# A change to a kernel

A Trainium2 kernel in raw Bass. Each change is traced through the code before it is run; then its result is given, and at the end why.

## The inputs

The reference program's inputs, by name, type and shape:

~~~text
x: float32 [8, 1024, 640]
ctx_2048: float32 [8, 64, 1024]
fside_Bx4x4_0: float32 [8, 4, 4]
L0_xattn_w_q: float32 [640, 640]
L0_xattn_w_k: float32 [1024, 640]
L0_xattn_w_v: float32 [1024, 640]
L0_xattn_w_k_ip: float32 [1024, 640]
L0_xattn_w_v_ip: float32 [1024, 640]
L0_xattn_w_out: float32 [640, 640]
L0_xattn_b_out: float32 [640]
~~~

## The kernel

This version passes the check below. Parts that the changes do not touch are left out, as marked.

~~~python
from contextlib import ExitStack
import concourse.bass as bass
from concourse import mybir
F32 = mybir.dt.float32
F32R = mybir.dt.float32r
ACT = mybir.ActivationFunctionType
ALU = mybir.AluOpType
AX = mybir.AxisListType
P = 128
HEADS, DH = 20, 32
NIP = 8
BOXES = 4
NEG = -10000.0
GRID = 32
GQ = 512
GT = GQ // P
RING = 4
LOADS = 6
def attention_kernel(nc, xT_dram, textT, ipT, bbox, w_q, w_k, w_v, w_k_ip, w_v_ip, w_out, b_out, grid_x, grid_y, outT):
    B, D, S = xT_dram.shape
    C, TT = textT.shape
    TI = ipT.shape[1]
    NTEXT = TT // B
    KEYS = NTEXT + NIP
    KD, KC = D // P, C // P
    GPB = S // GQ
    NG = B * GPB
    TPB = S // P
    HPT = P // DH
    PAIRS = HEADS // 2
    HP = P // 2
    CW = HPT * KEYS
    SW = HEADS * KEYS
    UNITS = GT * SW // 512
    HALF = D // 2
    PB = 2 * NTEXT
    NPB = B // 2
    SCALE = float(DH) ** -0.5
    x_half = xT_dram.rearrange("b (k p) (h q) -> h b p k q", p=P, q=GQ)
    out_half = outT.rearrange("b (m p) (h q) -> h b m p q", p=P, q=GQ)
    k_scratch = nc.dram_tensor("k_scratch", (P, B, KD * KEYS), F32).ap()
    v_scratch = nc.dram_tensor("v_scratch", (B, KEYS, D), F32).ap()
    whole = ExitStack()
    with whole:
        def sb(name, shape, dt=F32, stack=whole):
            return stack.enter_context(nc.sbuf_tensor(name, shape, dt))
        def sem(name):
            return whole.enter_context(nc.semaphore(name))
        bank = [whole.enter_context(nc.psum_tensor(f"bank{i}", [P, 512], F32)) for i in range(8)]
# ... lines 50 to 64 left out
        l_bank = bank[6:8]
        def wait(eng, s, value):
            if not (isinstance(value, int) and value <= 0):
                eng.wait_ge(s, value)
        def three(dst, a_hi, a_lo, b_hi, b_lo, first, last):
            nc.tensor.matmul(dst, a_hi, b_hi, start=first, stop=False)
            nc.tensor.matmul(dst, a_hi, b_lo, start=False, stop=False)
            return nc.tensor.matmul(dst, a_lo, b_hi, start=False, stop=last)
        def x_tile(t, k):
            return t[:, k * GQ:(k + 1) * GQ]
        def x_hi_part(act, g, u, k):
            nc.scalar.activation(x_tile(xT_hi, k), xin[:, u, k, :], ACT.Copy).then_inc(xT_hi_done, 1)
        def x_lo_part(dve, g, u, k):
            dve.wait_ge(xT_hi_done, KD * g + k + 1)
            nc.vector.tensor_tensor(x_tile(xT_lo, k), xin[:, u, k, :], x_tile(xT_hi, k).bitcast(F32), ALU.subtract).then_inc(xT_lo_done, 1)
        def q_steps(pe, g, m, k0=0, k1=KD):
            cols = slice(m * P, (m + 1) * P)
            for k in range(k0, k1):
                if m == 0:
                    pe.wait_ge(xT_lo_done, KD * g + k + 1)
                ins = three(l_bank[(m + 1) % 2][:], wq_hi[:, k, cols], wq_lo[:, k, cols], x_tile(xT_hi, k), x_tile(xT_lo, k), k == 0, k == KD - 1)
            if k1 == KD:
                ins.then_inc(q_ready, 1)
        def q_hi_part(act, g, m):
            act.wait_ge(q_ready, KD * g + m + 1)
            nc.scalar.activation(qT_hi[:, m, :], l_bank[(m + 1) % 2][:], ACT.Copy).then_inc(q_hi_done, 1)
        def q_lo_part(dve, g, m):
            dve.wait_ge(q_hi_done, KD * g + m + 1)
            nc.vector.tensor_tensor(qT_lo[:, m, :], l_bank[(m + 1) % 2][:], qT_hi[:, m, :].bitcast(F32), ALU.subtract).then_inc(q_lo_done, 1)
        def k_head(t, j):
            return t[j * DH:(j + 1) * DH, :, j, :]
        def k_hi_part(act, b):
            act.wait_ge(k_raw_loaded, 16 * (b + 1))
            for j in range(HPT):
                nc.scalar.activation(k_head(k_hi, j), k_raw[j * DH:(j + 1) * DH, :, :], ACT.Copy).then_inc(k_hi_built, 1)
        def k_lo_part(dve, b):
            for j in range(HPT):
                dve.wait_ge(k_hi_built, HPT * b + j + 1)
                nc.vector.tensor_tensor(k_head(k_lo, j), k_raw[j * DH:(j + 1) * DH, :, :], k_head(k_hi, j).bitcast(F32), ALU.subtract).then_inc(k_built, 1)
        def load_k(sp, b):
            sp.dma_start(k_raw[:].rearrange("p m k -> p (m k)"), k_scratch[:, b, :]).then_inc(k_raw_loaded, 16)
        setup = ExitStack()
        with setup:
# ... lines 108 to 124 left out
            def stream(name, k, ring=True):
                ring_place.append(len([r for r in ring_place if r is not None]) if ring else None)
                chunks.append((name, k))
# ... lines 128 to 140 left out
            def slot(name, k):
                return ring_place[chunks.index((name, k))] % RING
# ... lines 143 to 158 left out
            mask_step, v_stored, k_stored = sem("mask_step"), sem("v_stored"), sem("k_stored")
            def wait_lo(eng, name, k):
                c = chunks.index((name, k))
                eng.wait_ge(w_lo_done[c % 2], c // 2 + 1)
            REST = D - 512
            IP_BANKS = ((1, 0, 512), (7, 512, 512 + 2 * REST), (0, 512 + 2 * REST, 2 * D))
            with nc.Block() as block:
                @block.sync
                def _(sp):
                    def load_chunk(c):
                        if c >= LOADS:
                            wait_lo(sp, *chunks[c - LOADS])
                        name, k = chunks[c]
                        sp.dma_start(w_raw[:, c % LOADS, :], weights[name][k * P:(k + 1) * P, :]).then_inc(w_loaded[c % LOADS], 16)
                    for k in range(KC):
                        if k >= RING:
                            sp.wait_ge(ctx_lo_done, k - RING + 1)
                        sp.dma_start(ctx_raw[:, k % RING, 0:TT], textT[k * P:(k + 1) * P, :]).then_inc(ctx_loaded[k % RING], 16)
                        sp.dma_start(ctx_raw[:, k % RING, TT:TT + TI], ipT[k * P:(k + 1) * P, :]).then_inc(ctx_loaded[k % RING], 16)
                        load_chunk(k)
                        if k == RING - 1:
                            sp.dma_start(bias[:], b_out).then_inc(small_loaded, 16)
                            sp.dma_start(boxes[:].rearrange("p n f -> p (n f)"),
                                         bbox.rearrange("(o b) m f -> o (b m f)", o=1).broadcast_to([P, B * BOXES * 4])).then_inc(small_loaded, 16)
                            sp.dma_start(gx[:], grid_x).then_inc(small_loaded, 16)
                            sp.dma_start(gy[:], grid_y).then_inc(small_loaded, 16)
                    for c in range(KC, KC + LOADS + RING - 1):
                        load_chunk(c)
                    v_pairs = v_scratch.rearrange("(i j) k d -> j k i d", j=2)
                    sp.wait_ge(v_text_act, NPB)
                    sp.wait_ge(v_text_dve, NPB)
                    for j in range(2):
                        sp.dma_start(v_pairs[j, 0:NTEXT, :, :], v_text[j * NTEXT:(j + 1) * NTEXT, :, :]).then_inc(v_stored, 16)
                    for c in range(KC + LOADS + RING - 1, len(chunks)):
                        load_chunk(c)
                    sp.wait_ge(k_ipT_act, 1)
                    sp.wait_ge(k_text_act, (KD + 1) // 2)
                    sp.wait_ge(k_text_dve, KD // 2)
                    sp.dma_start(k_scratch.rearrange("p b n -> p (b n)"), k_all[:].rearrange("p b m k -> p (b m k)")).then_inc(k_stored, 16)
                    sp.wait_ge(ip_added, 3)
                    for b in range(B):
                        sp.dma_start(v_scratch[b, NTEXT:KEYS, :], v_ip[b * NIP:(b + 1) * NIP, :]).then_inc(v_stored, 16)
                    sp.wait_ge(k_stored, 16)
                    load_k(sp, 0)
                    sp.wait_ge(v_stored, 16 * (2 + B))
                @block.gpsimd
                def _(pool):
                    nc.gpsimd.memset(ident[:], 0.0).then_inc(ident_zeroed, 1)
                    pool.wait_ge(ident_zeroed, 1)
                    nc.gpsimd.affine_select(out=ident[:], in_=ident[:], compare_op=ALU.not_equal, fill=1.0, base=0,
                                            pattern=[[-1, P]], channel_multiplier=1).then_inc(ident_made, 1)
                    for buf in (k_hi, k_lo):
                        nc.gpsimd.memset(buf[:].rearrange("p m j k -> p (m j k)").bitcast(F32), 0.0).then_inc(k_zeroed, 1)
                    for c in range(1, len(chunks), 2):
                        hi, lo = split_dst(c)
                        pool.wait_ge(w_hi_done, c + 1)
                        nc.gpsimd.tensor_tensor(lo, w_raw[:, c % LOADS, :], hi.bitcast(F32), ALU.subtract).then_inc(w_lo_done[1], 1)
                @block.scalar
                def _(act):
                    def round_chunk(c):
                        act.wait_ge(w_loaded[c % LOADS], 16 * (c // LOADS + 1))
                        r = ring_place[c]
                        if r is not None and r >= RING:
                            r -= RING
                            if r < KC - 1:
                                act.wait_ge(w_used, r + 1)
                            elif r == KC - 1:
                                act.wait_ge(v_text_ready, 2 * NPB)
                            else:
                                k, of_ip = divmod(r - KC, 3)
                                act.wait_ge(w_used, KC - 1 + 3 * k + (3 if of_ip else 1))
                        nc.scalar.activation(split_dst(c)[0], w_raw[:, c % LOADS, :], ACT.Copy).then_inc(w_hi_done, 1)
                    for k in range(KC):
                        act.wait_ge(ctx_loaded[k % RING], 32 * (k // RING + 1))
                        nc.scalar.activation(ctxT_hi[:, k, :], ctx_raw[:, k % RING, 0:TT], ACT.Copy)
                        nc.scalar.activation(ipT_parts[:, k, 0, :], ctx_raw[:, k % RING, TT:TT + TI], ACT.Copy).then_inc(ctx_hi_done, 1)
                        round_chunk(k)
                    for c in range(KC, KC + RING - 1):
                        round_chunk(c)
                    act.dma_start(xin[:, 0, :, :], x_half[0, 0]).then_inc(x_loaded[0], 16)
                    for i in range(NPB):
                        act.wait_ge(v_text_ready, 2 * i + 1)
                        nc.scalar.activation(v_text[:, i, 0:HALF], bank[2 * i][0:PB, 0:HALF], ACT.Copy).then_inc(v_text_act, 1)
                    for c in range(KC + RING - 1, WO0):
                        round_chunk(c)
                        if chunks[c][0] == "q":
                            if chunks[c][1] == 0:
                                act.wait_ge(x_loaded[0], 16)
                            x_hi_part(act, 0, 0, chunks[c][1])
                    for n, (i, c0, c1) in enumerate(IP_BANKS):
                        act.wait_ge(ip_ready, n + 1)
                        nc.scalar.activation(ip_part[:, c0:c1], bank[i][TI:P, 0:c1 - c0], ACT.Copy).then_inc(ip_moved, 1)
                    for m in reversed(range(0, KD, 2)):
                        act.wait_ge(k_text_ready, KD)
                        nc.scalar.activation(k_all[:, :, m, 0:NTEXT], bank[2 + m][:, 0:TT].rearrange("p (b k) -> p b k", b=B),
                                             ACT.Copy, scale=SCALE).then_inc(k_text_act, 1)
                    act.wait_ge(k_ipT_ready, 1)
                    nc.scalar.activation(k_all[:, :, :, NTEXT:KEYS].rearrange("p b m k -> p m b k"),
                                         bank[1][:, 0:KD * TI].rearrange("p (m b k) -> p m b k", b=B, k=NIP), ACT.Copy, scale=SCALE).then_inc(k_ipT_act, 1)
                    act.dma_start(xin[:, 1, :, :], x_half[1, 0]).then_inc(x_loaded[1], 16)
                    for m in range(KD):
                        round_chunk(WO0 + m)
                        if m < KD - 1:
                            q_hi_part(act, 0, m)
                        if m == KD - 3:
                            act.wait_ge(k_zeroed, 2)
                            k_hi_part(act, 0)
                @block.vector
                def _(dve):
                    def lo_chunk(c):
                        if c % 2 == 0:
                            hi, lo = split_dst(c)
                            dve.wait_ge(w_hi_done, c + 1)
                            nc.vector.tensor_tensor(lo, w_raw[:, c % LOADS, :], hi.bitcast(F32), ALU.subtract).then_inc(w_lo_done[0], 1)
                    def make_mask():
                        steps = [0]
                        def step(ins):
                            ins.then_inc(mask_step, 1)
                            steps[0] += 1
                            dve.wait_ge(mask_step, steps[0])
                        def edge(f, cols=None):
                            e = boxes[:, :, f]
                            return e if cols is None else e.unsqueeze(2).broadcast_to([P, B * BOXES, cols])
# ... lines 282 to 297 left out
                    for k in range(KC):
                        dve.wait_ge(ctx_hi_done, k + 1)
                        nc.vector.tensor_tensor(ctxT_lo[:, k, :], ctx_raw[:, k % RING, 0:TT], ctxT_hi[:, k, :].bitcast(F32), ALU.subtract)
                        nc.vector.tensor_tensor(ipT_parts[:, k, 1, :], ctx_raw[:, k % RING, TT:TT + TI], ipT_parts[:, k, 0, :].bitcast(F32), ALU.subtract).then_inc(ctx_lo_done, 1)
                        lo_chunk(k)
                        if k == RING:
# ... lines 304 to 306 left out
                    for i in range(NPB):
                        dve.wait_ge(v_text_ready, 2 * i + 2)
                        nc.vector.tensor_copy(v_text[:, i, HALF:D], bank[2 * i + 1][0:PB, 0:HALF]).then_inc(v_text_dve, 1)
                    for c in range(KC + RING - 1, WO0):
                        lo_chunk(c)
                        if chunks[c][0] == "q":
                            x_lo_part(dve, 0, 0, chunks[c][1])
                    for n, (i, c0, c1) in enumerate(IP_BANKS):
                        dve.wait_ge(ip_moved, n + 1)
                        if i == 7:
                            nc.vector.tensor_tensor(v_ip[:, 512:D], bank[i][0:TI, 0:REST], ip_part[:, c0:c0 + REST], ALU.add)
                            nc.vector.tensor_tensor(k_ip[:, 512:D], bank[i][0:TI, REST:2 * REST], ip_part[:, c0 + REST:c1], ALU.add).then_inc(ip_added, 1)
                        else:
                            nc.vector.tensor_tensor((k_ip if i else v_ip)[:, 0:512], bank[i][0:TI, 0:512], ip_part[:, c0:c1], ALU.add).then_inc(ip_added, 1)
                    for m in range(1, KD, 2):
                        dve.wait_ge(k_text_ready, m + 1)
                        nc.vector.tensor_scalar(k_all[:, :, m, 0:NTEXT], bank[2 + m][:, 0:TT].rearrange("p (b k) -> p b k", b=B),
                                                SCALE, None, ALU.mult).then_inc(k_text_dve, 1)
                    for m in range(KD):
                        lo_chunk(WO0 + m)
# ... lines 327 to 331 left out
                def _(pe):
                    for k in range(KC):
# ... lines 334 to 336 left out
                        for n in range(2 * NPB):
# ... lines 338 to 340 left out
                            if k == KC - 1:
                                ins.then_inc(v_text_ready, 1)
                        if k < KC - 1:
                            ins.then_inc(w_used, 1)
                    def text_keys(k, tiles):
                        wait_lo(pe, "k", k)
                        s = slot("k", k)
                        for m in tiles:
                            if k == 0:
                                pe.wait_ge(v_text_dve if m % 2 else v_text_act, (2 + m) // 2 + 1)
                            rows = slice(m * P, (m + 1) * P)
                            ins = three(bank[2 + m][:, 0:TT], w_hi[:, s, rows], w_lo[:, s, rows], ctxT_hi[:, k, :], ctxT_lo[:, k, :], k == 0, k == KC - 1)
                            if k == KC - 1:
                                ins.then_inc(k_text_ready, 1)
                        if k < KC - 1:
                            ins.then_inc(w_used, 1)
                    def ip_keys_values(k):
                        wait_lo(pe, "v_ip", k)
# ... lines 359 to 361 left out
                        for i, c0, c1 in IP_BANKS:
                            if k == 0:
                                pe.wait_ge(v_text_dve if i % 2 else v_text_act, i // 2 + 1)
                            for part in (w_hi, w_lo):
                                if i == 7:
# ... lines 367 to 371 left out
                            if k == KC - 1:
                                ins.then_inc(ip_ready, 1)
                        if k < KC - 1:
                            ins.then_inc(w_used, 2)
                    for k in range(KC - 1):
                        text_keys(k, range(KD))
# ... lines 378 to 383 left out
                    for m in range(KD):
                        ins = nc.tensor.transpose(bank[1][:, m * TI:(m + 1) * TI], k_ip[:, m * P:(m + 1) * P], ident[0:TI, 0:TI])
                    ins.then_inc(k_ipT_ready, 1)
                    for m in range(KD):
                        if m == 0:
# ... lines 389 to 403 left out
        top, total, inv = sb("top", [P, GT, 2, HEADS]), sb("total", [P, GT, 2, HEADS]), sb("inv", [P, GT, 2, HEADS])
        s_bank, t_bank, v_bank = bank[0:4], bank[2:4], bank[4:6]
        v_raw_loaded, v_zeroed, v_hi_built, v_built = (sem(n) for n in ("v_raw_loaded", "v_zeroed", "v_hi_built", "v_built"))
        score_ready, pT_ready, pv_ready, out_ready = (sem(n) for n in ("score_ready", "pT_ready", "pv_ready", "out_ready"))
        score_copied, exp_done, res_done, pT_hi_done, pv_moved, oT_hi_done = (
            sem(n) for n in ("score_copied", "exp_done", "res_done", "pT_hi_done", "pv_moved", "oT_hi_done"))
        max_done, sum_done, inv_done, pT_lo_done, pv_added, out_done = (
            sem(n) for n in ("max_done", "sum_done", "inv_done", "pT_lo_done", "pv_added", "out_done"))
        mask_added, max_subbed, prob_done, oT_lo_done = (sem(n) for n in ("mask_added", "max_subbed", "prob_done", "oT_lo_done"))
        stored = [sem("stored0"), sem("stored1")]
        def units_for_tile(t):
            return -(-(t + 1) * SW // 512)
        def tile(t):
            return prob[:, t * SW:(t + 1) * SW].rearrange("p (h k) -> p h k", k=KEYS)
        def own_rows(p):
            return (slice(0, HP), slice(HP, P)) if p % 2 == 0 else (slice(HP, P), slice(0, HP))
        def q_ahead(before):
            return 2 if before else KD
        def q_slot(s, before):
            rest = KD - q_ahead(before)
            return [(q_ahead(before) + i // KD, i % KD) for i in range(s * rest, (s + 1) * rest)]
        def q_finished(s, before):
            return [m for m, k in q_slot(s, before) if k == KD - 1]
        def v_head(t, part, j):
            return t[j * HP:(j + 1) * HP, :, part, j * DH:(j + 1) * DH]
        def v_own(j):
            return v_raw[j * HP:(j + 1) * HP, :].rearrange("p (n c) -> p n c", n=PAIRS)[:, :, j * DH:(j + 1) * DH]
        SPANS = ((0, NTEXT), (NTEXT, KEYS))
        with nc.Block() as block:
            @block.sync
            def _(sp):
                def load_v(b):
                    wait(sp, v_built, 2 * b)
                    for h in range(2):
                        sp.dma_start(v_raw[h * KEYS:(h + 1) * KEYS, :], v_scratch[b]).then_inc(v_raw_loaded, 16)
                def group(g, u, b, stores, loads):
                    if loads and u == 0:
                        sp.wait_ge(k_built, HPT * (b + 1))
                        load_k(sp, b + 1)
                    if loads and u == 1:
                        load_v(b + 1)
                    if loads:
                        sp.wait_ge(res_done, KD * (g + 1))
                        sp.wait_ge(xT_lo_done, KD * (g + 1))
                        sp.dma_start(xin[:, u, :, :], x_half[u, b + 1]).then_inc(x_loaded[u], 16)
                    if stores:
                        for m in range(KD):
                            store(g - 1, 1 - u, b if u else b - 1, m)
                def store(g, u, b, m):
                    sp.wait_ge(out_done, KD * g + m + 1)
                    sp.dma_start(out_half[u, b, m], res[:, u, m, :]).then_inc(stored[u], 16)
                load_v(0)
                group(0, 0, 0, False, True)
                group(1, 1, 0, True, True)
                with sp.Fori(1, B - 1) as b:
                    group(2 * b, 0, b, True, True)
                    group(2 * b + 1, 1, b, True, True)
                group(NG - 2, 0, B - 1, True, False)
                group(NG - 1, 1, B - 1, True, False)
                for m in range(KD):
                    store(NG - 1, 1, B - 1, m)
                for u in range(2):
                    sp.wait_ge(stored[u], 16 * KD * NG // 2)
            @block.gpsimd
            def _(pool):
                def add_mask(g, t):
                    pool.wait_ge(score_copied, UNITS * g + units_for_tile(t))
                    ip = tile(t)[:, :, NTEXT:KEYS]
                    m = mask[:, GT * g + t, :].unsqueeze(1).broadcast_to([P, HEADS, NIP])
                    nc.gpsimd.tensor_tensor(ip, ip, m, ALU.add).then_inc(mask_added, 1)
                def sub_max(g, t):
                    pool.wait_ge(max_done, GT * g + t + 1)
                    for n, (k0, k1) in enumerate(SPANS):
                        s = tile(t)[:, :, k0:k1]
                        m = top[:, t, n, :].unsqueeze(2).broadcast_to([P, HEADS, k1 - k0])
                        ins = nc.gpsimd.tensor_tensor(s, s, m, ALU.subtract)
                    ins.then_inc(max_subbed, 1)
                def normalise(g, t):
                    pool.wait_ge(inv_done, GT * g + t + 1)
                    for n, (k0, k1) in enumerate(SPANS):
                        s = tile(t)[:, :, k0:k1]
                        r = inv[:, t, n, :].unsqueeze(2).broadcast_to([P, HEADS, k1 - k0])
                        ins = nc.gpsimd.tensor_tensor(s, s, r, ALU.mult)
                    ins.then_inc(prob_done, 1)
                def oT_part(g, m):
                    pool.wait_ge(oT_hi_done, KD * g + m + 1)
                    nc.gpsimd.tensor_tensor(oT_lo[:, m, :], o_raw[:, m % 2, :], oT_hi[:, m, :].bitcast(F32), ALU.subtract).then_inc(oT_lo_done, 1)
                def group(g, before):
                    add_mask(g, 0)
                    if before:
                        oT_part(g - 1, KD - 1)
                    add_mask(g, 1)
                    add_mask(g, 2)
                    sub_max(g, 0)
                    add_mask(g, 3)
                    for t in range(1, GT):
                        sub_max(g, t)
                    for t in range(GT):
                        normalise(g, t)
                    for m in range(KD - 1):
                        oT_part(g, m)
                nc.gpsimd.memset(v_parts[:].rearrange("p n s c -> p (n s c)").bitcast(F32), 0.0).then_inc(v_zeroed, 1)
                group(0, False)
                group(1, True)
                with pool.Fori(1, B - 1) as b:
                    group(2 * b, True)
                    group(2 * b + 1, True)
                group(NG - 2, True)
                group(NG - 1, True)
                oT_part(NG - 1, KD - 1)
            @block.scalar
            def _(act):
                def copy_scores(g, u):
                    act.wait_ge(score_ready, UNITS * g + u + 1)
                    nc.scalar.activation(prob[:, u * 512:(u + 1) * 512], s_bank[u % 4][:], ACT.Copy).then_inc(score_copied, 1)
                def exponentials(g, t):
                    act.wait_ge(max_subbed, GT * g + t + 1)
                    nc.scalar.activation(prob[:, t * SW:(t + 1) * SW], prob[:, t * SW:(t + 1) * SW], ACT.Exp).then_inc(exp_done, 1)
                def pT_part(g, p):
                    act.wait_ge(pT_ready, PAIRS * g + p + 1)
                    nc.scalar.activation(pT_hi[:, p % 2, :], t_bank[p % 2][:], ACT.Copy).then_inc(pT_hi_done, 1)
                def move_pv(g, p):
                    act.wait_ge(pv_ready, PAIRS * g + p + 1)
                    own, other = own_rows(p)
                    nc.scalar.activation(pv_part[own, :], v_bank[p % 2][other, :], ACT.Copy).then_inc(pv_moved, 1)
                def oT_part(g, m):
                    act.wait_ge(pv_added, PAIRS * g + 2 * m + 2)
                    nc.scalar.activation(oT_hi[:, m, :], o_raw[:, m % 2, :], ACT.Copy).then_inc(oT_hi_done, 1)
                def residual(g, u, b, m):
                    if m == 0:
                        wait(act, x_loaded[u], 16 * (b + 1))
                        wait(act, stored[u], 16 * KD * b)
                    nc.scalar.activation(res[:, u, m, :], xin[:, u, m, :], ACT.Identity, bias=bias[:, m:m + 1]).then_inc(res_done, 1)
                def v_hi_part(b):
                    act.wait_ge(v_zeroed, 1)
                    act.wait_ge(v_raw_loaded, 32 * (b + 1))
                    wait(act, pv_ready, PAIRS * GPB * b)
                    for j in range(2):
                        nc.scalar.activation(v_head(v_parts, 0, j), v_own(j), ACT.Copy).then_inc(v_hi_built, 1)
                def group(g, u, b, before, more):
                    def split_x(k0, k1):
                        if more:
                            if k0 == 0:
                                act.wait_ge(x_loaded[1 - u], 16 * (b + u + 1))
                                act.wait_ge(q_ready, KD * (g + 1))
                            for k in range(k0, k1):
                                x_hi_part(act, g + 1, 1 - u, k)
                    if not before:
                        split_x(0, KD)
                    for n in range(UNITS):
                        copy_scores(g, n)
                        if n == 1 and before:
                            oT_part(g - 1, KD - 1)
                    if before:
                        split_x(0, 3)
                    for t in range(GT):
                        exponentials(g, t)
                        if before and t == 0:
                            split_x(3, KD)
                        if not before and t < 3:
                            q_hi_part(act, g + 1, t)
                    for m in range(KD):
                        residual(g, u, b, m)
                    if u == 0:
                        v_hi_part(b)
                    elif more:
                        act.wait_ge(score_ready, UNITS * (g + 1))
                        k_hi_part(act, b + 1)
                    if more:
                        for m in range(0 if before else 3, q_ahead(before)):
                            q_hi_part(act, g + 1, m)
                    pT_part(g, 0)
                    pT_part(g, 1)
                    for s in range(KD):
                        if s:
                            oT_part(g, s - 1)
                        if more:
                            for m in q_finished(s, before):
                                q_hi_part(act, g + 1, m)
                        for p in (2 * s, 2 * s + 1):
                            move_pv(g, p)
                            if p + 2 < PAIRS:
                                pT_part(g, p + 2)
                q_hi_part(act, 0, KD - 1)
                group(0, 0, 0, False, True)
                group(1, 1, 0, True, True)
                with act.Fori(1, B - 1) as b:
                    group(2 * b, 0, b, True, True)
                    group(2 * b + 1, 1, b, True, True)
                group(NG - 2, 0, B - 1, True, True)
                group(NG - 1, 1, B - 1, True, False)
                oT_part(NG - 1, KD - 1)
            @block.vector
            def _(dve):
                def pT_part(g, p):
                    dve.wait_ge(pT_hi_done, PAIRS * g + p + 1)
                    nc.vector.tensor_tensor(pT_lo[:, p % 2, :], t_bank[p % 2][:], pT_hi[:, p % 2, :].bitcast(F32), ALU.subtract).then_inc(pT_lo_done, 1)
                def add_pv(g, p):
                    m, own = p // 2, own_rows(p)[0]
                    if p % 2 == 0:
                        wait(dve, oT_lo_done, KD * g + max(m - 1, 0))
                    dve.wait_ge(pv_moved, PAIRS * g + p + 1)
                    nc.vector.tensor_tensor(o_raw[own, m % 2, :], v_bank[p % 2][own, :], pv_part[own, :], ALU.add).then_inc(pv_added, 1)
                def maxima(g, t):
                    dve.wait_ge(mask_added, GT * g + t + 1)
                    for n, (k0, k1) in enumerate(SPANS):
                        ins = nc.vector.tensor_reduce(top[:, t, n, :], tile(t)[:, :, k0:k1], AX.X, ALU.max)
                    ins.then_inc(max_done, 1)
                def sums(g, t):
                    dve.wait_ge(exp_done, GT * g + t + 1)
                    for n, (k0, k1) in enumerate(SPANS):
                        nc.vector.tensor_reduce(total[:, t, n, :], tile(t)[:, :, k0:k1], AX.X, ALU.add).then_inc(sum_done, 1)
                    dve.wait_ge(sum_done, 2 * (GT * g + t + 1))
                    nc.vector.reciprocal(inv[:, t, :, :], total[:, t, :, :]).then_inc(inv_done, 1)
                def output(g, u, m):
                    if m == 0:
                        dve.wait_ge(res_done, KD * (g + 1))
                    dve.wait_ge(out_ready, KD * g + m + 1)
                    r = res[:, u, m, :]
                    nc.vector.tensor_tensor(r, l_bank[m % 2][:], r, ALU.add).then_inc(out_done, 1)
                def v_lo_part(b):
                    for j in range(2):
                        dve.wait_ge(v_hi_built, 2 * b + j + 1)
                        nc.vector.tensor_tensor(v_head(v_parts, 1, j), v_own(j), v_head(v_parts, 0, j).bitcast(F32), ALU.subtract).then_inc(v_built, 1)
                def group(g, u, b, before, more):
                    def split_x(k0, k1):
                        if more:
                            for k in range(k0, k1):
                                x_lo_part(dve, g + 1, 1 - u, k)
                    if not before:
                        split_x(0, KD)
                    for t in range(GT):
                        maxima(g, t)
                        if before and t == 2:
                            split_x(0, 2)
                    if before:
                        output(g - 1, 1 - u, 0)
                    else:
                        q_lo_part(dve, g + 1, 0)
                    for t in range(GT):
                        if before and t < 3:
                            split_x(t + 2, t + 3)
                        sums(g, t)
                        if before:
                            output(g - 1, 1 - u, t + 1)
                        elif t == 1 or t == 2:
                            q_lo_part(dve, g + 1, t)
                    if u == 0:
                        v_lo_part(b)
                    elif more:
                        k_lo_part(dve, b + 1)
                    if more:
                        for m in range(0 if before else 3, q_ahead(before)):
                            q_lo_part(dve, g + 1, m)
                    pT_part(g, 0)
                    pT_part(g, 1)
                    for s in range(KD):
                        if more:
                            for m in q_finished(s, before):
                                q_lo_part(dve, g + 1, m)
                        for p in (2 * s, 2 * s + 1):
                            add_pv(g, p)
                            if p + 2 < PAIRS:
                                pT_part(g, p + 2)
                q_lo_part(dve, 0, KD - 1)
                group(0, 0, 0, False, True)
                group(1, 1, 0, True, True)
                with dve.Fori(1, B - 1) as b:
                    group(2 * b, 0, b, True, True)
                    group(2 * b + 1, 1, b, True, True)
                group(NG - 2, 0, B - 1, True, True)
                group(NG - 1, 1, B - 1, True, False)
                for m in range(KD):
                    output(NG - 1, 1, m)
            @block.tensor
            def _(pe):
                def score_unit(g, n, b, new_batch):
                    if n < 2:
                        wait(pe, score_copied, UNITS * g)
                    elif n < 4:
                        wait(pe, pT_lo_done, PAIRS * g)
                    else:
                        pe.wait_ge(score_copied, UNITS * g + n - 3)
                    if n == 0 and new_batch:
                        pe.wait_ge(k_built, HPT * (b + 1))
                    for half in range(2):
                        t, m = divmod(2 * n + half, KD)
                        if t == 0:
                            pe.wait_ge(q_lo_done, KD * g + m + 1)
                        q_cols = slice(t * P, (t + 1) * P)
                        keys = [k[:, m, :, :].rearrange("p j k -> p (j k)") for k in (k_hi, k_lo)]
                        ins = three(s_bank[n % 4][:, half * CW:(half + 1) * CW], qT_hi[:, m, q_cols], qT_lo[:, m, q_cols], *keys, True, True)
                    ins.then_inc(score_ready, 1)
                def p_transpose(g, p):
                    if p < 2:
                        pe.wait_ge(score_copied, UNITS * (g + 1))
                    else:
                        pe.wait_ge(pT_lo_done, PAIRS * g + p - 1)
                    for t in range(GT):
                        if p == 0:
                            pe.wait_ge(prob_done, GT * g + t + 1)
                        src = prob[:, t * SW + p * P:t * SW + (p + 1) * P]
                        ins = nc.tensor.transpose(t_bank[p % 2][:, t * P:(t + 1) * P], src, ident[:])
                    ins.then_inc(pT_ready, 1)
                def pv_pair(g, p, b, new_batch):
                    if p == 0 and new_batch:
                        pe.wait_ge(v_built, 2 * (b + 1))
                    wait(pe, pv_added, PAIRS * g + max(p - 1, 0))
                    pe.wait_ge(pT_lo_done, PAIRS * g + p + 1)
                    v = v_parts[:, p, :, :].rearrange("p s c -> p (s c)")
                    nc.tensor.matmul(v_bank[p % 2][:], v, pT_hi[:, p % 2, :], start=True, stop=False)
                    nc.tensor.matmul(v_bank[p % 2][:], v, pT_lo[:, p % 2, :], start=False, stop=True).then_inc(pv_ready, 1)
                def out_tile(g, m, more=True):
                    if m >= 2:
                        pe.wait_ge(out_done, KD * g + m - 1)
                    elif more:
                        pe.wait_ge(q_lo_done, KD * (g + 2))
                    else:
                        pe.wait_ge(out_done, KD * g)
                    cols = slice(m * P, (m + 1) * P)
                    for k in range(KD):
                        if m == 0:
                            pe.wait_ge(oT_lo_done, KD * g + k + 1)
                        ins = three(l_bank[m % 2][:], wo_hi[:, k, cols], wo_lo[:, k, cols], oT_hi[:, k, :], oT_lo[:, k, :], k == 0, k == KD - 1)
                    ins.then_inc(out_ready, 1)
                def group(g, b, new_batch, before, more):
                    for n in range(UNITS):
                        score_unit(g, n, b, new_batch)
                    if before:
                        for m in range(KD):
                            out_tile(g - 1, m)
                    if more:
                        for m in range(q_ahead(before)):
                            if m < 2:
                                wait(pe, out_done, KD * g - (1 if m == 0 else 0))
                            else:
                                pe.wait_ge(q_lo_done, KD * (g + 1) + m - 1)
                            q_steps(pe, g + 1, m)
                    p_transpose(g, 0)
                    p_transpose(g, 1)
                    for s in range(KD):
                        if more:
                            for m, k in q_slot(s, before):
                                if k == 0:
                                    pe.wait_ge(q_lo_done, KD * (g + 1) + m - 1)
                                q_steps(pe, g + 1, m, k, k + 1)
                        for p in (2 * s, 2 * s + 1):
                            pv_pair(g, p, b, new_batch)
                            if p + 2 < PAIRS:
                                p_transpose(g, p + 2)
                group(0, 0, True, False, True)
                group(1, 0, False, True, True)
                with pe.Fori(1, B - 1) as b:
                    group(2 * b, b, True, True, True)
                    group(2 * b + 1, b, False, True, True)
                group(NG - 2, B - 1, True, True, True)
                group(NG - 1, B - 1, False, True, False)
                for m in range(KD):
                    out_tile(NG - 1, m, more=False)
_WEIGHTS = ["L0_xattn_w_q", "L0_xattn_w_k", "L0_xattn_w_v", "L0_xattn_w_k_ip", "L0_xattn_w_v_ip", "L0_xattn_w_out"]
def kernel(**inputs):
    import numpy as np
    import concourse.bacc as bacc
# ... lines 767 to 784 left out
    for name, a in laid_out.items():
        a = np.ascontiguousarray(a)
        arrays[f"in_{name}"] = a
        args.append(nc.dram_tensor(f"in_{name}", a.shape, mybir.dt.from_np(a.dtype), kind="ExternalInput").ap())
    args.append(nc.dram_tensor("outT", (x.shape[0], x.shape[2], x.shape[1]), F32, kind="ExternalOutput").ap())
# ... lines 790 to 793 left out
~~~

## The check

Each version is built for the chip and then run in the instruction-level simulator with its race detector on. The run must end, and the outputs must be finite and agree with the reference within bounds. A version can fail by a data race, a semaphore race, a deadlock, NaN or inf, wrong values, a read of memory that it has not written, or a refusal by the build. The simulator fills memory that was never written with NaN and refuses most reads of bytes that still belong to an earlier tile.

## Change 1, to the kernel above

~~~diff
--- before.py
+++ after.py
@@ -410,6 +410,7 @@
         max_done, sum_done, inv_done, pT_lo_done, pv_added, out_done = (
             sem(n) for n in ("max_done", "sum_done", "inv_done", "pT_lo_done", "pv_added", "out_done"))
         mask_added, max_subbed, prob_done, oT_lo_done = (sem(n) for n in ("mask_added", "max_subbed", "prob_done", "oT_lo_done"))
+        last_max_subbed, last_prob_done = sem("last_max_subbed"), sem("last_prob_done")
         stored = [sem("stored0"), sem("stored1")]
         def units_for_tile(t):
             return -(-(t + 1) * SW // 512)
@@ -429,6 +430,18 @@
         def v_own(j):
             return v_raw[j * HP:(j + 1) * HP, :].rearrange("p (n c) -> p n c", n=PAIRS)[:, :, j * DH:(j + 1) * DH]
         SPANS = ((0, NTEXT), (NTEXT, KEYS))
+        def turns(shared):
+            return (0, 1, 3, 2) if shared else (0, 1, 2, 3)
+        def subtract_top(eng, t):
+            for n, (k0, k1) in enumerate(SPANS):
+                s = tile(t)[:, :, k0:k1]
+                ins = eng.tensor_tensor(s, s, top[:, t, n, :].unsqueeze(2).broadcast_to([P, HEADS, k1 - k0]), ALU.subtract)
+            return ins
+        def scale_by_inv(eng, t):
+            for n, (k0, k1) in enumerate(SPANS):
+                s = tile(t)[:, :, k0:k1]
+                ins = eng.tensor_tensor(s, s, inv[:, t, n, :].unsqueeze(2).broadcast_to([P, HEADS, k1 - k0]), ALU.mult)
+            return ins
         with nc.Block() as block:
             @block.sync
             def _(sp):
@@ -471,53 +484,49 @@
                     ip = tile(t)[:, :, NTEXT:KEYS]
                     m = mask[:, GT * g + t, :].unsqueeze(1).broadcast_to([P, HEADS, NIP])
                     nc.gpsimd.tensor_tensor(ip, ip, m, ALU.add).then_inc(mask_added, 1)
-                def sub_max(g, t):
+                def sub_max(g, t, count):
                     pool.wait_ge(max_done, GT * g + t + 1)
-                    for n, (k0, k1) in enumerate(SPANS):
-                        s = tile(t)[:, :, k0:k1]
-                        m = top[:, t, n, :].unsqueeze(2).broadcast_to([P, HEADS, k1 - k0])
-                        ins = nc.gpsimd.tensor_tensor(s, s, m, ALU.subtract)
-                    ins.then_inc(max_subbed, 1)
-                def normalise(g, t):
-                    pool.wait_ge(inv_done, GT * g + t + 1)
-                    for n, (k0, k1) in enumerate(SPANS):
-                        s = tile(t)[:, :, k0:k1]
-                        r = inv[:, t, n, :].unsqueeze(2).broadcast_to([P, HEADS, k1 - k0])
-                        ins = nc.gpsimd.tensor_tensor(s, s, r, ALU.mult)
-                    ins.then_inc(prob_done, 1)
+                    subtract_top(nc.gpsimd, t).then_inc(max_subbed, count)
+                def normalise(g, t, shared, count):
+                    pool.wait_ge(inv_done, GT * g + turns(shared).index(t) + 1)
+                    scale_by_inv(nc.gpsimd, t).then_inc(prob_done, count)
                 def oT_part(g, m):
                     pool.wait_ge(oT_hi_done, KD * g + m + 1)
                     nc.gpsimd.tensor_tensor(oT_lo[:, m, :], o_raw[:, m % 2, :], oT_hi[:, m, :].bitcast(F32), ALU.subtract).then_inc(oT_lo_done, 1)
-                def group(g, before):
+                def group(g, before, shared=0):
+                    tiles = [(t, 1) for t in range(GT)] if not shared else [(t, 1 + t // (GT - 2)) for t in range(GT - 1)]
                     add_mask(g, 0)
                     if before:
                         oT_part(g - 1, KD - 1)
                     add_mask(g, 1)
                     add_mask(g, 2)
-                    sub_max(g, 0)
-                    add_mask(g, 3)
-                    for t in range(1, GT):
-                        sub_max(g, t)
-                    for t in range(GT):
-                        normalise(g, t)
+                    for t, count in tiles:
+                        sub_max(g, t, count)
+                        if t == 0:
+                            add_mask(g, 3)
+                    for t, count in tiles:
+                        normalise(g, t, shared, count)
                     for m in range(KD - 1):
                         oT_part(g, m)
                 nc.gpsimd.memset(v_parts[:].rearrange("p n s c -> p (n s c)").bitcast(F32), 0.0).then_inc(v_zeroed, 1)
-                group(0, False)
+                group(0, False, 1)
                 group(1, True)
                 with pool.Fori(1, B - 1) as b:
                     group(2 * b, True)
                     group(2 * b + 1, True)
                 group(NG - 2, True)
-                group(NG - 1, True)
+                group(NG - 1, True, 2)
                 oT_part(NG - 1, KD - 1)
             @block.scalar
             def _(act):
                 def copy_scores(g, u):
                     act.wait_ge(score_ready, UNITS * g + u + 1)
                     nc.scalar.activation(prob[:, u * 512:(u + 1) * 512], s_bank[u % 4][:], ACT.Copy).then_inc(score_copied, 1)
-                def exponentials(g, t):
-                    act.wait_ge(max_subbed, GT * g + t + 1)
+                def exponentials(g, t, shared):
+                    if shared and t == GT - 1:
+                        act.wait_ge(last_max_subbed, shared)
+                    else:
+                        act.wait_ge(max_subbed, GT * g + t + 1)
                     nc.scalar.activation(prob[:, t * SW:(t + 1) * SW], prob[:, t * SW:(t + 1) * SW], ACT.Exp).then_inc(exp_done, 1)
                 def pT_part(g, p):
                     act.wait_ge(pT_ready, PAIRS * g + p + 1)
@@ -540,7 +549,7 @@
                     wait(act, pv_ready, PAIRS * GPB * b)
                     for j in range(2):
                         nc.scalar.activation(v_head(v_parts, 0, j), v_own(j), ACT.Copy).then_inc(v_hi_built, 1)
-                def group(g, u, b, before, more):
+                def group(g, u, b, before, more, shared=0):
                     def split_x(k0, k1):
                         if more:
                             if k0 == 0:
@@ -556,12 +565,12 @@
                             oT_part(g - 1, KD - 1)
                     if before:
                         split_x(0, 3)
-                    for t in range(GT):
-                        exponentials(g, t)
-                        if before and t == 0:
+                    for n, t in enumerate(turns(shared)):
+                        exponentials(g, t, shared)
+                        if before and n == 0:
                             split_x(3, KD)
-                        if not before and t < 3:
-                            q_hi_part(act, g + 1, t)
+                        if not before and n < 3:
+                            q_hi_part(act, g + 1, n)
                     for m in range(KD):
                         residual(g, u, b, m)
                     if u == 0:
@@ -585,13 +594,13 @@
                             if p + 2 < PAIRS:
                                 pT_part(g, p + 2)
                 q_hi_part(act, 0, KD - 1)
-                group(0, 0, 0, False, True)
+                group(0, 0, 0, False, True, 1)
                 group(1, 1, 0, True, True)
                 with act.Fori(1, B - 1) as b:
                     group(2 * b, 0, b, True, True)
                     group(2 * b + 1, 1, b, True, True)
                 group(NG - 2, 0, B - 1, True, True)
-                group(NG - 1, 1, B - 1, True, False)
+                group(NG - 1, 1, B - 1, True, False, 2)
                 oT_part(NG - 1, KD - 1)
             @block.vector
             def _(dve):
@@ -609,11 +618,11 @@
                     for n, (k0, k1) in enumerate(SPANS):
                         ins = nc.vector.tensor_reduce(top[:, t, n, :], tile(t)[:, :, k0:k1], AX.X, ALU.max)
                     ins.then_inc(max_done, 1)
-                def sums(g, t):
-                    dve.wait_ge(exp_done, GT * g + t + 1)
+                def sums(g, t, n):
+                    dve.wait_ge(exp_done, GT * g + n + 1)
                     for n, (k0, k1) in enumerate(SPANS):
                         nc.vector.tensor_reduce(total[:, t, n, :], tile(t)[:, :, k0:k1], AX.X, ALU.add).then_inc(sum_done, 1)
-                    dve.wait_ge(sum_done, 2 * (GT * g + t + 1))
+                    dve.wait_ge(sum_done, 2 * (GT * g + n + 1))
                     nc.vector.reciprocal(inv[:, t, :, :], total[:, t, :, :]).then_inc(inv_done, 1)
                 def output(g, u, m):
                     if m == 0:
@@ -625,7 +634,7 @@
                     for j in range(2):
                         dve.wait_ge(v_hi_built, 2 * b + j + 1)
                         nc.vector.tensor_tensor(v_head(v_parts, 1, j), v_own(j), v_head(v_parts, 0, j).bitcast(F32), ALU.subtract).then_inc(v_built, 1)
-                def group(g, u, b, before, more):
+                def group(g, u, b, before, more, shared=0):
                     def split_x(k0, k1):
                         if more:
                             for k in range(k0, k1):
@@ -636,18 +645,24 @@
                         maxima(g, t)
                         if before and t == 2:
                             split_x(0, 2)
+                    if shared:
+                        dve.wait_ge(max_done, GT * (g + 1))
+                        subtract_top(nc.vector, GT - 1).then_inc(last_max_subbed, 1)
                     if before:
                         output(g - 1, 1 - u, 0)
                     else:
                         q_lo_part(dve, g + 1, 0)
-                    for t in range(GT):
-                        if before and t < 3:
-                            split_x(t + 2, t + 3)
-                        sums(g, t)
+                    for n, t in enumerate(turns(shared)):
+                        if before and n < 3:
+                            split_x(n + 2, n + 3)
+                        sums(g, t, n)
+                        if shared and n == 3:
+                            dve.wait_ge(inv_done, GT * (g + 1) - 1)
+                            scale_by_inv(nc.vector, GT - 1).then_inc(last_prob_done, 1)
                         if before:
-                            output(g - 1, 1 - u, t + 1)
-                        elif t == 1 or t == 2:
-                            q_lo_part(dve, g + 1, t)
+                            output(g - 1, 1 - u, n + 1)
+                        elif n == 1 or n == 2:
+                            q_lo_part(dve, g + 1, n)
                     if u == 0:
                         v_lo_part(b)
                     elif more:
@@ -666,13 +681,13 @@
                             if p + 2 < PAIRS:
                                 pT_part(g, p + 2)
                 q_lo_part(dve, 0, KD - 1)
-                group(0, 0, 0, False, True)
+                group(0, 0, 0, False, True, 1)
                 group(1, 1, 0, True, True)
                 with dve.Fori(1, B - 1) as b:
                     group(2 * b, 0, b, True, True)
                     group(2 * b + 1, 1, b, True, True)
                 group(NG - 2, 0, B - 1, True, True)
-                group(NG - 1, 1, B - 1, True, False)
+                group(NG - 1, 1, B - 1, True, False, 2)
                 for m in range(KD):
                     output(NG - 1, 1, m)
             @block.tensor
@@ -694,13 +709,15 @@
                         keys = [k[:, m, :, :].rearrange("p j k -> p (j k)") for k in (k_hi, k_lo)]
                         ins = three(s_bank[n % 4][:, half * CW:(half + 1) * CW], qT_hi[:, m, q_cols], qT_lo[:, m, q_cols], *keys, True, True)
                     ins.then_inc(score_ready, 1)
-                def p_transpose(g, p):
+                def p_transpose(g, p, shared):
                     if p < 2:
                         pe.wait_ge(score_copied, UNITS * (g + 1))
                     else:
                         pe.wait_ge(pT_lo_done, PAIRS * g + p - 1)
                     for t in range(GT):
-                        if p == 0:
+                        if p == 0 and shared and t == GT - 1:
+                            pe.wait_ge(last_prob_done, shared)
+                        elif p == 0:
                             pe.wait_ge(prob_done, GT * g + t + 1)
                         src = prob[:, t * SW + p * P:t * SW + (p + 1) * P]
                         ins = nc.tensor.transpose(t_bank[p % 2][:, t * P:(t + 1) * P], src, ident[:])
@@ -726,7 +743,7 @@
                             pe.wait_ge(oT_lo_done, KD * g + k + 1)
                         ins = three(l_bank[m % 2][:], wo_hi[:, k, cols], wo_lo[:, k, cols], oT_hi[:, k, :], oT_lo[:, k, :], k == 0, k == KD - 1)
                     ins.then_inc(out_ready, 1)
-                def group(g, b, new_batch, before, more):
+                def group(g, b, new_batch, before, more, shared=0):
                     for n in range(UNITS):
                         score_unit(g, n, b, new_batch)
                     if before:
@@ -739,8 +756,8 @@
                             else:
                                 pe.wait_ge(q_lo_done, KD * (g + 1) + m - 1)
                             q_steps(pe, g + 1, m)
-                    p_transpose(g, 0)
-                    p_transpose(g, 1)
+                    p_transpose(g, 0, shared)
+                    p_transpose(g, 1, shared)
                     for s in range(KD):
                         if more:
                             for m, k in q_slot(s, before):
@@ -750,14 +767,14 @@
                         for p in (2 * s, 2 * s + 1):
                             pv_pair(g, p, b, new_batch)
                             if p + 2 < PAIRS:
-                                p_transpose(g, p + 2)
-                group(0, 0, True, False, True)
+                                p_transpose(g, p + 2, shared)
+                group(0, 0, True, False, True, 1)
                 group(1, 0, False, True, True)
                 with pe.Fori(1, B - 1) as b:
                     group(2 * b, b, True, True, True)
                     group(2 * b + 1, b, False, True, True)
                 group(NG - 2, B - 1, True, True, True)
-                group(NG - 1, B - 1, False, True, False)
+                group(NG - 1, B - 1, False, True, False, 2)
                 for m in range(KD):
                     out_tile(NG - 1, m, more=False)
 _WEIGHTS = ["L0_xattn_w_q", "L0_xattn_w_k", "L0_xattn_w_v", "L0_xattn_w_k_ip", "L0_xattn_w_v_ip", "L0_xattn_w_out"]
~~~

### Trace

1. Hunks in order.
 - Two semaphores are added, `last_max_subbed` and `last_prob_done`.
 - Helpers `turns`, `subtract_top` and `scale_by_inv` are added. They touch `prob`, `top` and `inv`.
 - Pool: `sub_max` and `normalise` take a count. In a shared group, Pool's `sub_max` and `normalise` handle tiles 0 to 2 only, and the wait on `inv_done` goes by position in `turns`.
 - Scalar: `exponentials` runs in `turns` order. Tile 3 of a shared group waits on `last_max_subbed`.
 - Vector: `sums` takes a position `n`, which enters the waits on `exp_done` and `sum_done`. Shared groups add a subtract and a scale of tile 3.
 - Tensor: `p_transpose` waits on `last_prob_done` for tile 3 of a shared group.
 - Shared groups are g = 0 (shared = 1) and g = NG - 1 (shared = 2).

2. Sizes. The two halves of a score unit fill 512 columns, so CW = 256, KEYS = 64 and SW = 1280. With GT = 4, UNITS = 10. PAIRS = 10 and KD = 5. The new code allocates no buffers, so no space sum is needed.

3. Pool counts. Do the counts still total four per shared group? `1 + t // (GT - 2)` gives 1, 1, 2 for t = 0, 1, 2. In g = 0 `max_subbed` goes 1, 2, 4. Scalar waits at 1, 2 and 3, and the last is met by tile 2's increment. The first wait of g = 1 is 5, which still needs a new increment. `prob_done` follows the same sequence. Closed by `tiles`.

4. The new Vector subtract. Who wrote its operands? `maxima(0, 3)` waits for `mask_added` 4, which follows all ten `score_copied`, so prob tile 3 is complete. `dve.wait_ge(max_done, GT * (g + 1))` is 4 in g = 0, so `top[:, 3]` has landed and the reductions have read the tile. The Trainium skill, on the Vector engine, warns that the pipeline drain does not make a same-engine read-after-write safe; this wait supplies the ordering. The operands are SBUF F32 tensors starting at partition 0, one quadrant, so the skill's different-quadrant hang does not apply. Pool meanwhile changes tiles 0 to 2, which are other bytes.

5. Scalar order in g = 0: tile 0 at `max_subbed` 1, tile 1 at 2, tile 3 at `last_max_subbed` 1, tile 2 at `max_subbed` 3. The Vector subtract comes before `q_lo_part(dve, g + 1, 0)`, so tile 3's exponential needs nothing that Vector does later. No cycle forms there.

6. The rewritten `sums`, line by line:
 - `def sums(g, t, n):`
 - `dve.wait_ge(exp_done, GT * g + n + 1)`
 - `for n, (k0, k1) in enumerate(SPANS):` with `.then_inc(sum_done, 1)` inside
 - `dve.wait_ge(sum_done, 2 * (GT * g + n + 1))`

 Which `n` does the last wait see? The loop variable has the same name as the new parameter, and Python has one local `n` per call. SPANS has two entries, so after the loop `n` is 1 whatever was passed. In the old code the wait used `t`, which the loop did not touch.

7. First trip, g = 0, position 0, t = 0. The first wait is `exp_done` >= 1, with the passed value 0, and it is met. Two reductions raise `sum_done` from 0 to 2. The second wait is `2 * (0 + 1 + 1)` = 4. Who can supply the missing two? Every increment of `sum_done` is in `sums`, on Vector, and the next pair belongs to the call for position 1, behind this wait in Vector's stream. Nothing raises 2 to 4, so Vector stops here.

8. The other positions, to see the extent. Position 1 would wait for 4 and be right. Positions 2 and 3 would wait for 4 where 6 and 8 are needed, so the reciprocal could read `total` before the reductions finish. For g = 1 the wait is `2 * (4 + 2)` = 12 while position 0 reaches only 10, so it would stop as well, as would each iteration of the Fori. The stop in g = 0 comes before all of these.

9. Does another engine break the stop? Pool's `normalise(0, 0, ...)` waits for `inv_done` 1, whose reciprocal sits behind the stuck wait. Tensor's `p_transpose(0, 0, shared)` needs `prob_done` 1 from that Pool instruction. Scalar needs `q_ready` and later `pT_ready`; even if it goes further, it never increments `sum_done`. Vector's earlier items in g = 0 are reachable: `split_x`, the maxima, the subtract and `q_lo_part(dve, 1, 0)`, which needs Scalar's `q_hi_part` after exponential 0. So the wait is reached and held on every schedule.

10. Does similar shadowing occur elsewhere? In Vector's `group`, `n` is the enumerate variable and the `n` inside `sums` is local to that function, so `n == 3` and `output(g - 1, 1 - u, n + 1)` are intact. `sub_max`, `subtract_top` and `scale_by_inv` do not use `n` as a position. Scalar's earlier `for n in range(UNITS)` ends before the new loop begins.

11. Remaining places. `normalise` waits for `inv_done` at 1, 2 and 4 for tiles 0, 1 and 2, which matches the order 0, 1, 3, 2. The Vector scale waits for `inv_done` 3, tile 3's reciprocal, and tile 3's exponential is covered by `exp_done` 3. Tensor waits for `last_prob_done` 1, then 2 in the last group, and each value has one source. Reuse of prob tile 3 in g = 1 follows the transposes through `score_ready`. These close by themselves, but lie behind the stop or do not bear on it.

12. Weighing. The certain fault is the `sum_done` wait in the first call of `sums`: it asks for 4 when only 2 can arrive, with Vector as sole producer. The too-low waits of later positions are never reached. No earlier race, illegal operand or unwritten read was found. The forecast is a hang in the first group.

Verdict before the run: it deadlocks (chance of passing: 2 in 100).

### Result

The version deadlocked.

~~~text
DeadlockException: Deadlock detected!
simulate(): machine quiescent with 76 timeline(s) still parked — deadlock:
  core 0 I-1077: parked on SemWait { wait: SyncWait { sync_type: semaphore, id: 147, ant_name: Some("v_built"), wait_mode: sem_ge_imm, wait_value: Some(2), wait_reg: None }, receive_overhead_ns: 0 }
  core 0 I-1285: parked on SemWait { wait: SyncWait { sync_type: semaphore, id: 160, ant_name: Some("inv_done"), wait_mode: sem_ge_imm, wait_value: Some(1), wait_reg: None }, receive_overhead_ns: 35 }
  core 0 I-1690: parked on SemWait { wait: SyncWait { sync_type: semaphore, id: 107, ant_name: Some("q_ready"), wait_mode: sem_ge_imm, wait_value: Some(9), wait_reg: None }, receive_overhead_ns: 8 }
[cut]
~~~

## Trying a fix

Step 7 found it. I-1285, `inv_done` 1, is Pool's `normalise` for tile 0; I-1690, `q_ready` 9, is Scalar's `q_hi_part(act, 1, 3)`; I-1077, `v_built` 2, is Sync's `load_v(1)`. All need Vector past `sum_done` 4. Renaming the inner variable preserves the position.

~~~diff
--- before.py
+++ after.py
@@ -621,6 +621,6 @@
                 def sums(g, t, n):
                     dve.wait_ge(exp_done, GT * g + n + 1)
-                    for n, (k0, k1) in enumerate(SPANS):
-                        nc.vector.tensor_reduce(total[:, t, n, :], tile(t)[:, :, k0:k1], AX.X, ALU.add).then_inc(sum_done, 1)
+                    for i, (k0, k1) in enumerate(SPANS):
+                        nc.vector.tensor_reduce(total[:, t, i, :], tile(t)[:, :, k0:k1], AX.X, ALU.add).then_inc(sum_done, 1)
                     dve.wait_ge(sum_done, 2 * (GT * g + n + 1))
                     nc.vector.reciprocal(inv[:, t, :, :], total[:, t, :, :]).then_inc(inv_done, 1)
~~~

The waits on `sum_done` become 2, 4, 6 and 8 in group 0, each equal to the increments already issued, and 10 at the start of group 1. No buffer or semaphore is added. The risk is a fault hidden behind the stop, in the tile order 0, 1, 3, 2 or the jump of `prob_done` from 2 to 4; both counts close on recounting, so a pass is likely. Chance of passing: 93 in 100.

The patched version passed the check.

The pass confirms that the rebound name was the fault and that the new tile order and counts hold in the simulator; the patched version was not run on a chip. The patch cures the fault: the wait takes the passed position again. It adds no wait or order and gives up no part of the change. Giving the parameter of `sums` another name, in its waits too, would do as well.

## Why change 1 failed

The rule is Python scoping: a parameter and a loop variable of one name are one local, and the loop leaves its last value there. The printed counts then decide the case. The earlier kernel used `t` in the wait on `sum_done`, and its loop over `n` left `t` alone. A chip would hang too, as the Trainium skill on debugging hangs lists unsatisfiable semaphore waits as a cause.

The trace in hindsight. The forecast of a deadlock was right. Steps 6 and 7 decide the case, and they hold. The too-low waits of step 8 come from the same name, and the patched version lacks them. Its pass also settles, for the simulator, the tile order, the added Vector work and the counts of steps 3 to 5 and 11.

To carry over. When a function gains a parameter, check whether a loop or an assignment inside it rebinds that name before a later use. Where the use is in a wait, compute the wait value of each call against the increments that can come before it.
